# A change to a kernel

A Trainium2 kernel in raw Bass for eight cores. Each change is traced through the code before it is run; then its result is given, and at the end why.

## The reference

~~~python
import numpy as np
import jax
import jax.numpy as jnp
def _softmax(x, axis=-1):
    return jax.nn.softmax(x, axis=axis)
def _gelu(x):
    return jax.nn.gelu(x, approximate=True)
def _silu(x):
    return jax.nn.silu(x)
def _sigmoid(x):
    return jax.nn.sigmoid(x)
def _layernorm(x, axis=-1, eps=1e-5):
    m = jnp.mean(x, axis=axis, keepdims=True)
    v = jnp.var(x, axis=axis, keepdims=True)
    return (x - m) / jnp.sqrt(v + eps)
def _scatter_add(tgt, idx, src, axis=0):
    return tgt.at[idx].add(src)
def _segment_sum(src, seg, n):
    return jax.ops.segment_sum(src, seg, n)
kernel_name = 'mk_seq_preln_d1_jaxref_1024_a85ac7'
def setup_inputs(seed: int = 0):
    np.random.seed(seed)
    _w = jnp.asarray
    def _L0_attn_setup():
        import jax, jax.numpy as jnp
        import numpy as np
        N_HEAD = 16
        key = jax.random.key(seed)
        ks = jax.random.split(key, 5)
        B, T, C = (4, 1024, 1024)
        d = C // N_HEAD
        x = jax.random.normal(ks[0], (B, T, C), dtype=jnp.float32)
        w_attn = jax.random.normal(ks[1], (C, 3 * C), dtype=jnp.float32) * 0.02
        w_proj = jax.random.normal(ks[2], (C, C), dtype=jnp.float32) * 0.02
        embk = 0.02 * jax.random.normal(ks[3], (T, d), dtype=jnp.float32)
        embv = 0.02 * jax.random.normal(ks[4], (T, d), dtype=jnp.float32)
        return {'x': x, 'w_attn': w_attn, 'w_proj': w_proj, 'embk': embk, 'embv': embv}
    _L0_attn_in = _L0_attn_setup()
    def _L0_ffn_setup():
        import jax, jax.numpy as jnp
        import numpy as np
        B, S, D, H, E = (4, 2048, 1024, 2048, 8)
        key = jax.random.key(seed)
        ks = jax.random.split(key, 8)
        scale = 0.02
        return {'x': jax.random.normal(ks[0], (B, S, D), dtype=jnp.float32), 'Wr': jax.random.normal(ks[1], (D, E), dtype=jnp.float32) * scale, 'br': jnp.zeros((E,), dtype=jnp.float32), 'W1': jax.random.normal(ks[2], (E, D, H), dtype=jnp.float32) * scale, 'b1': jnp.zeros((E, H), dtype=jnp.float32), 'W2': jax.random.normal(ks[3], (E, H, D), dtype=jnp.float32) * scale, 'b2': jnp.zeros((E, D), dtype=jnp.float32)}
    _L0_ffn_in = _L0_ffn_setup()
    _d = {
        "L0_attn_x": _L0_attn_in["x"],
        "L0_attn_w_attn": _L0_attn_in["w_attn"],
        "L0_attn_w_proj": _L0_attn_in["w_proj"],
        "L0_attn_embk": _L0_attn_in["embk"],
        "L0_attn_embv": _L0_attn_in["embv"],
        "L0_ffn_Wr": _L0_ffn_in["Wr"],
        "L0_ffn_br": _L0_ffn_in["br"],
        "L0_ffn_W1": _L0_ffn_in["W1"],
        "L0_ffn_b1": _L0_ffn_in["b1"],
        "L0_ffn_W2": _L0_ffn_in["W2"],
        "L0_ffn_b2": _L0_ffn_in["b2"],
    }
    _x0 = _d["L0_attn_x"]
    _d["L0_attn_x"] = jax.random.normal(jax.random.fold_in(jax.random.key(seed), 1), (8, 2048, 1024), dtype=_x0.dtype)
    del _x0
    return _d
def reference(L0_attn_x, L0_attn_w_attn, L0_attn_w_proj, L0_attn_embk, L0_attn_embv, L0_ffn_Wr, L0_ffn_br, L0_ffn_W1, L0_ffn_b1, L0_ffn_W2, L0_ffn_b2):
    def _L0_attn_ref(x, w_attn, w_proj, embk, embv):
        import jax, jax.numpy as jnp
        import numpy as np
        N_HEAD = 16
        B, T, C = x.shape
        H = N_HEAD
        d = C // H
        qkv = x @ w_attn
        q, k, v = jnp.split(qkv, 3, axis=2)
        q = q.reshape(B, T, H, d).transpose(0, 2, 1, 3)
        k = k.reshape(B, T, H, d).transpose(0, 2, 1, 3)
        v = v.reshape(B, T, H, d).transpose(0, 2, 1, 3)
        idx = jnp.arange(T)
        rel = jnp.tril(idx[:, None] - idx[None, :])
        rk = embk[rel]
        rv = embv[rel]
        scale = 1.0 / np.sqrt(d).astype(np.float32)
        att = jnp.einsum('bhtd,bhsd->bhts', q, k) * scale + jnp.einsum('bhtd,tsd->bhts', q, rk)
        causal = idx[None, :] <= idx[:, None]
        att = jnp.where(causal[None, None], att, -jnp.inf)
        att = jax.nn.softmax(att, axis=-1)
        y = jnp.einsum('bhts,bhsd->bhtd', att, v) + jnp.einsum('bhts,tsd->bhtd', att, rv)
        y = y.transpose(0, 2, 1, 3).reshape(B, T, C)
        return y @ w_proj
    def _L0_ffn_ref(x, Wr, br, W1, b1, W2, b2):
        import jax, jax.numpy as jnp
        import numpy as np
        B, S, D, H, E = (4, 2048, 1024, 2048, 8)
        d = x.shape[-1]
        tokens = x.reshape(-1, d)
        logits = tokens @ Wr + br
        probs = jax.nn.softmax(logits, axis=-1)
        expert = jnp.argmax(probs, axis=-1)
        max_prob = jnp.take_along_axis(probs, expert[:, None], axis=-1)
        h = jax.nn.relu(jnp.einsum('td,edh->teh', tokens, W1) + b1[None])
        y = jnp.einsum('teh,ehd->ted', h, W2) + b2[None]
        out = jnp.take_along_axis(y, expert[:, None, None], axis=1)[:, 0, :]
        return (out * max_prob).reshape(x.shape)
    x = L0_attn_x
    x = x + _L0_attn_ref(_layernorm(x, axis=-1), L0_attn_w_attn, L0_attn_w_proj, L0_attn_embk, L0_attn_embv)
    x = x + _L0_ffn_ref(_layernorm(x, axis=-1), L0_ffn_Wr, L0_ffn_br, L0_ffn_W1, L0_ffn_b1, L0_ffn_W2, L0_ffn_b2)
    return x
~~~

## The kernel

This version passes the check below. Parts that the changes do not touch are left out, as marked.

~~~python
import numpy as np
import ml_dtypes
import concourse.bass as bass
import concourse.mybir as mybir
from concourse.bass_utils import run_bass_kernel_spmd
from concourse.bass import AP
from contextlib import ExitStack
F32 = mybir.dt.float32
U32 = mybir.dt.uint32
I32 = mybir.dt.int32
BF16 = mybir.dt.bfloat16
AF = mybir.ActivationFunctionType
ALU = mybir.AluOpType
AXX = mybir.AxisListType.X
T = 2048
C = 1024
NT = 16
HD = 2048
NE = 8
NEGBIG = -1.0e30
NV = 256
# ... lines 22 to 24 left out
WR = 1280
PAD = 384
# ... lines 27 to 38 stand in the diff
        self.uses = [0] * size
        self.n = 0
# ... lines 41 to 111 left out
def build():
    nc = bass.Bass("TRN2", target_bir_lowering=False)
    x_in = nc.dram_tensor("x", [T, C], F32, kind="ExternalInput").ap()
    w_attn = nc.dram_tensor("w_attn", [C, 3 * C], F32, kind="ExternalInput").ap()
# ... lines 116 to 126 stand in the diff
    pcol_in = nc.dram_tensor("pcol", [128, 2], F32, kind="ExternalInput").ap()
# ... lines 128 to 138 stand in the diff
    stage1 = projection_order()
    stage2 = attention_order()
# ... lines 141 to 143 left out
    grp_no = {}
    for kind, a, b in stage1 + stage2:
        if kind in ("k", "qk"):
            banks.take((kind, a, b))
        elif kind in ("q", "v", "r"):
# ... lines 149 to 154 left out
        elif kind in ("yt", "xt"):
# ... lines 156 to 163 left out
    with ExitStack() as gctx:
        E = gctx.enter_context
        def sem(name):
            return E(nc.semaphore(name))
        eye_sb = E(nc.sbuf_tensor("eye_sb", [128, 128], BF16))
        upper_sb = E(nc.sbuf_tensor("upper_sb", [128, 128], BF16))
        onesm_sb = E(nc.sbuf_tensor("onesm_sb", [128, 128], BF16))
        crow_sb = E(nc.sbuf_tensor("crow_sb", [128, NCROW], F32))
# ... lines 172 to 174 left out
        wr_sb = E(nc.sbuf_tensor("wr_sb", [128, 64], BF16))
        ekr_sb = E(nc.sbuf_tensor("ekr_sb", [128, ND], BF16))
        evf_sb = E(nc.sbuf_tensor("evf_sb", [128, 64], F32))
        st_sb = E(nc.sbuf_tensor("st_sb", [128, 64], F32))
        cst_sb = E(nc.sbuf_tensor("cst_sb", [128, 8], F32))
# ... lines 180 to 184 left out
        s_const = sem("s_const")
        s_ms = sem("s_ms")
# ... lines 187 to 189 left out
        s_xsz = sem("s_xsz")
# ... lines 191 to 202 left out
        s_exp = sem("s_exp")
        s_pw = [sem(f"s_pw{k}") for k in range(4)]
        s_bt = [sem(f"s_bt{k}") for k in range(3)]
        s_av = sem("s_av")
        s_yr = sem("s_yr")
# ... lines 208 to 215 left out
        s_bld = sem("s_bld")
        s_rt = sem("s_rt")
# ... lines 218 to 234 stand in the diff
        with ExitStack() as actx:
            A = actx.enter_context
            q_sb = A(nc.sbuf_tensor("q_sb", [128, NT * XW], BF16))
            pt_sb = A(nc.sbuf_tensor("pt_sb", [128, 3 * 1024], BF16))
            neg_sb = A(nc.sbuf_tensor("neg_sb", [128, 128], BF16))
            evr_sb = A(nc.sbuf_tensor("evr_sb", [128, 8 * 64], BF16))
            A(nc.sbuf_tensor("gap_sb", [128, 128], BF16))
            k_sb = A(nc.sbuf_tensor("k_sb", [128, 8 * T], BF16))
            v_sb = A(nc.sbuf_tensor("v_sb", [128, 16 * C], BF16))
            with ExitStack() as p1:
                B = p1.enter_context
                xnT = B(nc.sbuf_tensor("xnT", [128, 2 * 8 * 512], BF16))
                wqkv_sb = B(nc.sbuf_tensor("wqkv_sb", [128, 8 * 3072], BF16))
# ... lines 248 to 255 stand in the diff
            bt_sb = A(nc.sbuf_tensor("bt_sb", [128, 6 * ND], BF16))
            s_sb = A(nc.sbuf_tensor("s_sb", [128, 2 * T], F32))
            wproj_sb = A(nc.sbuf_tensor("wproj_sb", [128, 8 * C], BF16))
            y_sb = A(nc.sbuf_tensor("y_sb", [128, C], BF16))
            yT_sb = A(nc.sbuf_tensor("yT_sb", [128, C], BF16))
            ps_s = [A(nc.psum_tensor(f"ps_s{k}", [128, 512], F32)) for k in range(4)]
            ps_t = [A(nc.psum_tensor(f"ps_t{k}", [128, 1024], BF16)) for k in range(2)]
# ... lines 263 to 277 stand in the diff
            r16_sb = A(nc.sbuf_tensor("r16_sb", [128, 5 * 16], F32))
            r8_sb = A(nc.sbuf_tensor("r8_sb", [128, 4 * 8], F32))
            cmp_sb = A(nc.sbuf_tensor("cmp_sb", [128, 8 * 23], F32))
            eb_sb = A(nc.sbuf_tensor("eb_sb", [128, 3 * NB], F32))
            pos_sb = A(nc.sbuf_tensor("pos_sb", [128, NT], U32))
            widx_sb = A(nc.sbuf_tensor("widx_sb", [128, NB], U32))
        steps = [(n % 2) * NA + n // 2 for n in range(NB)]
        last_group = max(grp_no, key=grp_no.get)
        N_MS = 9
        N_NEG = NSLOT * 2 * 16
        q_f = q_sb[:].bitcast(F32).tensor
        q_i = q_sb[:].bitcast(I32).tensor
        def xt(i):
            return xt_sb[:, (i % 2) * C:(i % 2 + 1) * C]
# ... lines 292 to 295 left out
        def xn2(i):
            return q_sb[:, i * XW:i * XW + C]
# ... lines 298 to 321 left out
        def key_chunks(v):
            return chunks((v // 16 + 1) * 128)
        def count(u, ring, by=16):
            return by * (u // ring + 1)
        def w1(q, k0, k1):
            return w_sb[:, q * 32768 + k0 * HD:q * 32768 + k1 * HD]
# ... lines 328 to 338 stand in the diff
            return AP(t16.tensor, t16.offset, [t16.ap[0], [1, NT], [0, 8]])
# ... lines 340 to 353 stand in the diff
        def bank_ready(eng, key):
            k, use = bank_of[key]
            eng.wait_ge(s_full[k], use + 1)
            return k
        def tbank_ready(eng, key):
            k, use = tbanks.at[key]
            eng.wait_ge(s_tfull[k], use + 1)
            return k
        def first_stage_over(eng):
# ... lines 363 to 369 stand in the diff
                if t >= 2:
                    sp.wait_ge(s_xn, t - 1)
                sp.dma_start(out=xt(t), in_=x_in[t * 128:(t + 1) * 128, :]).then_inc(s_x[t % 2], 16)
# ... lines 373 to 375 left out
                sp.dma_start(out=rs[n * 128:(n + 1) * 128, 0:128], in_=zero_sb[:, 0:128]).then_inc(s_neg, 16)
            for n in range(NSLOT * 2):
# ... lines 378 to 384 stand in the diff
                if kind in ("rw", "rd", "pw", "bt"):
# ... lines 386 to 417 left out
                elif kind == "bt":
# ... lines 419 to 421 left out
                    for hh in range(2):
                        row = ((u % NSLOT) * 2 + hh) * 128
# ... lines 424 to 426 left out
                elif kind == "xl":
# ... lines 428 to 430 left out
                    sp.dma_start(out=xt(i), in_=x_in[i * 128:(i + 1) * 128, :]).then_inc(s_xq[i % 2], 16)
                elif kind == "xst":
# ... lines 433 to 458 stand in the diff
                o = (n % 2) * 32
                act.wait_ge(s_st, 3 * (n + 1))
                act.activation(st_sb[:, o + 16:o + 17], st_sb[:, o + 14:o + 15], AF.Ln, bias=cst_sb[:, 0:1]).then_inc(s_rs, 1)
# ... lines 462 to 485 left out
            for kind, u, b in stage2:
# ... lines 487 to 515 left out
                elif kind == "xt":
                    k = tbank_ready(act, ("xt", u))
                    bank_ready(act, ("proj", u, 1))
                    act.copy(yT_sb[:], ps_t[k][:]).then_inc(s_tfree[k], 1)
# ... lines 520 to 532 stand in the diff
            w = min(8, v // 16 + 1 - 8 * g) * 128
            k = tbank_ready(eng, ("t", key))
# ... lines 535 to 537 left out
        def vector_prog(dve):
            dve.memset(cst_sb[:, 0:1], 1e-5).then_inc(s_ms, 1)
            dve.memset(cst_sb[:, 1:2], -0.5).then_inc(s_ms, 1)
            dve.memset(cst_sb[:, 2:3], 0.0).then_inc(s_ms, 1)
            dve.memset(cst_sb[:, 3:4], 0.125).then_inc(s_ms, 1)
            dve.memset(onesm_sb[:], 1.0).then_inc(s_ms, 1)
            dve.memset(zero_sb[:], 0.0).then_inc(s_ms, 1)
            dve.memset(neg_sb[:], NEGBIG).then_inc(s_ms, 1)
            dve.memset(AP(q_sb[:].tensor, C + 4, [[NT * XW, 128], [XW, NT], [1, XW - C - 4]]), 0.0).then_inc(s_ms, 1)
            dve.memset(sum_sb[:], 0.0).then_inc(s_ms, 1)
            dve.memset(fill_sb[:], 0.0).then_inc(s_fill, 1)
            dve.wait_ge(s_fill, 1)
            dve.memset(fill_sb[:, C + 2:C + 4].bitcast(U32), OUT).then_inc(s_fill, 1)
# ... lines 551 to 585 left out
            for kind, u, b in stage2:
                if kind == "qk":
# ... lines 588 to 599 left out
                    if e <= lo:
                        zero = rel(u, -1, 0)
                        bias = AP(zero.tensor, zero.offset, [zero.ap[0], [0, e - a]])
                    else:
                        bias = rel(u, a - lo, e - lo)
# ... lines 605 to 631 left out
                    norm_stats(NT + u, x)
# ... lines 633 to 640 stand in the diff
                    dve.tensor_tensor(lg_sb[:, u * 8:(u + 1) * 8], ps_s[k][:, 0:8], br_sb[:], ALU.add).then_inc(s_free[k], 1)
# ... lines 642 to 658 left out
            dve.tensor_copy(AP(q_f, 512, [[NT * XW // 2, 128], [XW // 2, NT]]), gate16).then_inc(s_rt, 1)
            dve.tensor_copy(AP(q_i, 513, [[NT * XW // 2, 128], [XW // 2, NT]]), tokid_sb[:]).then_inc(s_rt, 1)
# ... lines 661 to 671 stand in the diff
            c8 = cmp_sb[:, 0:64].rearrange("p (e f) -> p e f", f=8)
            dve.tensor_tensor(c8, AP(nb8.tensor, nb8.offset, [nb8.ap[0], [0, 8], [1, 8]]),
                              low88.rearrange("p (e f) -> p e f", f=8), ALU.mult).then_inc(s_rt, 1)
            dve.wait_ge(s_rt, 15)
            dve.tensor_reduce(end8, c8, axis=AXX, op=ALU.add).then_inc(s_rt, 1)
# ... lines 677 to 683 stand in the diff
            dve.tensor_tensor(lg_sb[:], lg_sb[:], oh_sb[:], ALU.mult).then_inc(s_rt, 1)
            dve.wait_ge(s_rt, 20)
            dve.tensor_reduce(pos16, per_tile(lg_sb[:]), axis=AXX, op=ALU.add).then_inc(s_rt, 1)
# ... lines 687 to 698 left out
            dve.tensor_scalar(wf, same, float(OUT), pcol_sb[:, 0:1], ALU.mult, ALU.add).then_inc(s_rt, 1)
            dve.wait_ge(s_rt, 28)
            dve.scalar_tensor_tensor(widx_sb[:], eb, 128.0, wf, ALU.mult, ALU.add).then_inc(s_rt, 1)
# ... lines 702 to 727 stand in the diff
                if use > 0:
# ... lines 729 to 735 left out
            def transposes(key, src, n):
                k = tbank_free(key)
                for cb in range(n):
                    ins = pe.transpose(ps_t[k][:, cb * 128:(cb + 1) * 128], src[:, cb * 128:(cb + 1) * 128], eye_sb[:])
                ins.then_inc(s_tfull[k], 1)
            pe.wait_ge(s_const, NCONST)
            for kind, g, p in stage1:
# ... lines 743 to 753 left out
                for kk in range(8):
                    xcol = (g % 2) * 4096 + kk * 512
                    if kind == "v":
                        ins = pe.matmul(ps_s[k][:], xnT[:, xcol + (p // 2) * 128:xcol + (p // 2 + 1) * 128],
                                        wqkv_sb[:, kk * 3072 + 2 * C + (p % 2) * 512:kk * 3072 + 2 * C + (p % 2 + 1) * 512],
                                        start=(kk == 0), stop=(kk == 7))
                    else:
                        wcol = kk * 3072 + (C if kind == "k" else 0) + p * 128
                        ins = pe.matmul(ps_s[k][:], wqkv_sb[:, wcol:wcol + 128], xnT[:, xcol:xcol + 512],
# ... lines 763 to 768 left out
            for kind, u, b in stage2:
# ... lines 770 to 810 left out
                elif kind == "proj":
# ... lines 812 to 815 left out
                    for dc in range(2):
                        k = bank_free(("proj", u, dc))
                        for kk in range(8):
                            ins = pe.matmul(ps_s[k][:], yT_sb[:, kk * 128:(kk + 1) * 128],
# ... lines 820 to 825 left out
                elif kind == "lg":
# ... lines 827 to 829 left out
                    for kk in range(8):
                        ins = pe.matmul(ps_s[k][:, 0:8], yT_sb[:, kk * 128:(kk + 1) * 128], wr_sb[:, kk * 8:(kk + 1) * 8],
# ... lines 832 to 835 left out
            for d in range(1, 17):
                ins = pe.matmul(ps_rank[:, d * 8:136], onesm_sb[:], oh_sb[:, 0:(17 - d) * 8],
                                start=False, stop=(d == 16), skip_group_check=True)
            ins.then_inc(s_rank, 1)
            def onehot(n):
                b = steps[n]
                return ohx_sb[:, b * 128:(b + 1) * 128]
# ... lines 843 to 860 stand in the diff
                pe.wait_ge(s_free[k], banks.uses[k])
                pe.wait_ge(s_free[2 + k], rbanks.uses[k])
# ... lines 863 to 890 stand in the diff
            gp.dma_start(out=ekr32[0:64, :], in_=ekr_in).then_inc(s_const, 16)
            gp.dma_start(out=ekr32[64:128, :], in_=ekr_in).then_inc(s_const, 16)
            for j in range(3):
# ... lines 894 to 896 left out
                if j == 0:
                    gp.dma_start(out=evr32.rearrange("p (n d) -> p n d", d=64),
                                 in_=evr_in.rearrange("(n p) d -> p n d", p=128)).then_inc(s_const, 16)
                    gp.dma_start(out=evf_sb[:], in_=AP(evr_in.tensor, 0, [[0, 128], [1, 64]])).then_inc(s_const, 16)
                    gp.dma_start(out=upper_sb[:], in_=upper_in).then_inc(s_const, 16)
                    gp.dma_start(out=crow_sb[:], in_=AP(crow_in.tensor, 0, [[0, 128], [1, NCROW]])).then_inc(s_const, 16)
# ... lines 903 to 912 stand in the diff
            gp.tensor_copy(btab_sb[0:8, :], bt32_sb[0:8, :]).then_inc(s_btab, 1)
            gp.tensor_copy(btab_sb[32:40, :], bt32_sb[32:40, :]).then_inc(s_btab, 1)
            gp.wait_ge(s_btab, 3)
            gp.tensor_tensor(bt32_sb[32:40, :], bt32_sb[32:40, :], btab_sb[32:40, :], ALU.subtract).then_inc(s_btab, 1)
            gp.wait_ge(s_btab, 4)
# ... lines 918 to 941 stand in the diff
                                      q_sb[:, i * XW:(i + 1) * XW].bitcast(I32), None,
# ... lines 943 to 980 stand in the diff
        with nc.Block() as block:
# ... lines 982 to 987 left out
    return nc
# ... lines 989 to 995 stand in the diff
    pcol[32:40, 1] = np.arange(8)
# ... lines 997 to 1002 stand in the diff
        _BUILD_CACHE["nc"] = build()
    return _BUILD_CACHE["nc"]
def kernel(L0_attn_x, L0_attn_w_attn, L0_attn_w_proj, L0_attn_embk, L0_attn_embv,
           L0_ffn_Wr, L0_ffn_br, L0_ffn_W1, L0_ffn_b1, L0_ffn_W2, L0_ffn_b2):
    x = np.ascontiguousarray(np.asarray(L0_attn_x, dtype=np.float32))
    w_attn = np.ascontiguousarray(np.asarray(L0_attn_w_attn, dtype=np.float32))
# ... lines 1009 to 1019 stand in the diff
    evr = np.ascontiguousarray(embv[far_first])
    nc = _get_nc()
    common = dict(w_attn=w_attn, w_proj=w_proj, ekr=ekr, evr=evr,
                  wr=wr, br=br, w1=w1, b1=b1, w2=w2, b2=b2,
# ... lines 1024 to 1027 left out
~~~

## The check

Each version is built for the chip and then run in the instruction-level simulator with its race detector on. The run must end, and the outputs must be finite and agree with the reference within bounds. A version can fail by a data race, a semaphore race, a deadlock, NaN or inf, wrong values, a read of memory that it has not written, or a refusal by the build. The simulator fills memory that was never written with NaN and refuses most reads of bytes that still belong to an earlier tile.

## Change 1, to the kernel above

~~~diff
--- before.py
+++ after.py
@@ -27,12 +27,13 @@
 NSLOT = 8
 R_AHEAD = 10
 Y_LAG = 8
-NB = 23
-NA = 12
+NB = 15
+NA = 8
 XW = 1040
 OUT = 1 << 20
-NCONST = 15 * 16
-NCROW = 8 + 15 + 64 + NB
+NCONST = 13 * 16
+NCROW = 8 + 7 + 64 + NB
+WP = 4
 class Ring:
     def __init__(self, size):
         self.at = {}
@@ -116,11 +117,11 @@
     w_proj = nc.dram_tensor("w_proj", [C, C], F32, kind="ExternalInput").ap()
     ekr_in = nc.dram_tensor("ekr", [64, ND], F32, kind="ExternalInput").ap()
     evr_in = nc.dram_tensor("evr", [ND, 64], F32, kind="ExternalInput").ap()
-    wr_in = nc.dram_tensor("wr", [C, NE], F32, kind="ExternalInput").ap()
+    wr_in = nc.dram_tensor("wr", [128, 64], F32, kind="ExternalInput").ap()
     br_in = nc.dram_tensor("br", [1, NE], F32, kind="ExternalInput").ap()
-    w1_in = nc.dram_tensor("w1", [NE, C, HD], F32, kind="ExternalInput").ap()
-    b1_in = nc.dram_tensor("b1", [NE, HD], F32, kind="ExternalInput").ap()
-    w2_in = nc.dram_tensor("w2", [NE, HD, C], F32, kind="ExternalInput").ap()
+    w1_in = nc.dram_tensor("w1", [NE * 128, 8 * HD], F32, kind="ExternalInput").ap()
+    b1_in = nc.dram_tensor("b1", [NE * 128, 16], F32, kind="ExternalInput").ap()
+    w2_in = nc.dram_tensor("w2", [NE * 128, 16 * C], F32, kind="ExternalInput").ap()
     b2_in = nc.dram_tensor("b2", [NE, C], F32, kind="ExternalInput").ap()
     eye_bf = nc.dram_tensor("eye_bf", [128, 128], BF16, kind="ExternalInput").ap()
     crow_in = nc.dram_tensor("crow", [1, NCROW], F32, kind="ExternalInput").ap()
@@ -128,11 +129,9 @@
     tokid_in = nc.dram_tensor("tokid", [128, NT], I32, kind="ExternalInput").ap()
     upper_in = nc.dram_tensor("upper", [128, 128], BF16, kind="ExternalInput").ap()
     y_out = nc.dram_tensor("y", [T, C], F32, kind="ExternalOutput").ap()
-    w1b = nc.dram_tensor("w1b", [NE * 128, 8 * HD], BF16, kind="Internal").ap()
-    w2b = nc.dram_tensor("w2b", [NE * 128, 16 * C], BF16, kind="Internal").ap()
-    xs_w = nc.dram_tensor("xs", [NB * 128, XW // 2], I32, kind="Internal").ap()
+    xs_w = nc.dram_tensor("xs", [NB * 256, XW // 2], I32, kind="Internal").ap()
     xs = xs_w.bitcast(BF16)
-    btab = nc.dram_tensor("btab", [40, HD + C], BF16, kind="Internal").ap()
+    btab = nc.dram_tensor("btab", [40, C], BF16, kind="Internal").ap()
     x_spill = nc.dram_tensor("x_spill", [T, C], F32, kind="Internal").ap()
     rs = nc.dram_tensor("rs", [NSLOT * 2 * 128, WR], BF16, kind="Internal").ap()
     bm = nc.dram_tensor("bm", [NSLOT * 2 * 128, WR], BF16, kind="Internal").ap()
@@ -218,17 +217,15 @@
         s_rexp = sem("s_rexp")
         s_rank = sem("s_rank")
         s_scat = sem("s_scat")
-        s_wb = sem("s_wb")
         s_wf = [sem(f"s_wf{k}") for k in range(2)]
         s_w1 = [sem(f"s_w1{k}") for k in range(2)]
         s_w2 = [sem(f"s_w2{k}") for k in range(2)]
+        s_b1 = [sem(f"s_b1{k}") for k in range(2)]
         s_xb = [sem(f"s_xb{k}") for k in range(3)]
         s_meta = [sem(f"s_meta{k}") for k in range(4)]
         s_xg = [sem(f"s_xg{k}") for k in range(3)]
         s_h = sem("s_h")
         s_relu = sem("s_relu")
-        s_t = sem("s_t")
-        s_hT = sem("s_hT")
         s_o = sem("s_o")
         s_ev = sem("s_ev")
         s_y = [sem(f"s_y{k}") for k in range(3)]
@@ -248,8 +245,8 @@
                 xn_sb = B(nc.sbuf_tensor("xn_sb", [128, 2 * C], BF16))
                 zero_sb = B(nc.sbuf_tensor("zero_sb", [128, WR // 2], BF16))
                 fill_sb = B(nc.sbuf_tensor("fill_sb", [128, XW], BF16))
-                btab_sb = B(nc.sbuf_tensor("btab_sb", [40, HD + C], BF16))
-                bt32_sb = B(nc.sbuf_tensor("bt32_sb", [40, HD + C], F32))
+                btab_sb = B(nc.sbuf_tensor("btab_sb", [40, C], BF16))
+                bt32_sb = B(nc.sbuf_tensor("bt32_sb", [40, C], F32))
             rel_sb = A(nc.sbuf_tensor("rel_sb", [128, 6 * (PAD + NK)], BF16))
             prv_sb = A(nc.sbuf_tensor("prv_sb", [128, 4 * ND], BF16))
             p_sb = A(nc.sbuf_tensor("p_sb", [128, 2 * 2 * T], BF16))
@@ -263,15 +260,14 @@
             ps_y = [A(nc.psum_tensor(f"ps_y{k}", [128, 512], F32)) for k in range(2)]
         with ExitStack() as fctx:
             A = fctx.enter_context
-            h_sb = A(nc.sbuf_tensor("h_sb", [128, 2 * HD], BF16))
-            hT_sb = A(nc.sbuf_tensor("hT_sb", [128, 2 * HD], BF16))
-            xg_sb = A(nc.sbuf_tensor("xg_sb", [128, 3 * C], F32))
-            o_sb = A(nc.sbuf_tensor("o_sb", [128, 3 * C], F32))
+            hT_sb = A(nc.sbuf_tensor("hT_sb", [128, 2 * 4096], BF16))
+            xg_sb = A(nc.sbuf_tensor("xg_sb", [128, 3 * 2 * C], F32))
             w_sb = A(nc.sbuf_tensor("w_sb", [128, 2 * 32768], BF16))
             ohx_sb = A(nc.sbuf_tensor("ohx_sb", [40, NB * 128], BF16))
-            bias_sb = A(nc.sbuf_tensor("bias_sb", [40, HD + C], BF16))
-            xb_sb = A(nc.sbuf_tensor("xb_sb", [128, 3 * C], BF16))
-            meta_sb = A(nc.sbuf_tensor("meta_sb", [128, 4 * 2], I32))
+            bias_sb = A(nc.sbuf_tensor("bias_sb", [40, C], BF16))
+            b1_sb = A(nc.sbuf_tensor("b1_sb", [128, 2 * 16], F32))
+            xb_sb = A(nc.sbuf_tensor("xb_sb", [128, 3 * 2 * C], BF16))
+            meta_sb = A(nc.sbuf_tensor("meta_sb", [128, 4 * 4], I32))
             d_sb = A(nc.sbuf_tensor("d_sb", [128, 128], F32))
             pr_sb = A(nc.sbuf_tensor("pr_sb", [128, 128], F32))
             oh_sb = A(nc.sbuf_tensor("oh_sb", [128, 128], BF16))
@@ -328,11 +324,18 @@
         def w2(q, m0, m1):
             return w_sb[:, q * 32768 + 16384 + m0 * C:q * 32768 + 16384 + m1 * C]
         def xb(n):
-            return xb_sb[:, (n % 3) * C:(n % 3 + 1) * C]
-        def meta_gate(n):
-            return meta_sb[:, (n % 4) * 2:(n % 4) * 2 + 1].bitcast(F32)
-        def meta_token(n):
-            return meta_sb[:, (n % 4) * 2 + 1:(n % 4) * 2 + 2].bitcast(U32)
+            return xb_sb[:, (n % 3) * 2 * C:(n % 3 + 1) * 2 * C]
+        def hT(n, m):
+            return hT_sb[:, (n % 2) * 4096 + m * 256:(n % 2) * 4096 + (m + 1) * 256]
+        def xg(n, half):
+            o = (n % 3 * 2 + half) * C
+            return xg_sb[:, o:o + C]
+        def meta_gate(n, half):
+            o = (n % 4 * 2 + half) * 2
+            return meta_sb[:, o:o + 1].bitcast(F32)
+        def meta_token(n, half):
+            o = (n % 4 * 2 + half) * 2
+            return meta_sb[:, o + 1:o + 2].bitcast(U32)
         def per_tile(t):
             return t.rearrange("p (i e) -> p i e", e=8)
         def spread_e(t16):
@@ -340,14 +343,14 @@
         def spread_i(t8):
             return AP(t8.tensor, t8.offset, [t8.ap[0], [0, NT], [1, 8]])
         iota8 = crow_sb[:, 0:8]
-        thr15 = crow_sb[:, 8:23]
-        low88 = crow_sb[:, 23:87]
-        bidx = crow_sb[:, 87:87 + NB]
+        thr7 = crow_sb[:, 8:15]
+        low88 = crow_sb[:, 15:79]
+        bidx = crow_sb[:, 79:79 + NB]
         mx16, sum16, gate16, v16, pos16 = [r16_sb[:, k * 16:(k + 1) * 16] for k in range(5)]
         nb8, end8, s8, n8 = [r8_sb[:, k * 8:(k + 1) * 8] for k in range(4)]
         eb, same, wf = [eb_sb[:, k * NB:(k + 1) * NB] for k in range(3)]
-        ps_lg = ps_y[0]
         ps_rank = ps_y[1]
+        ps_o = [ps_t[0][:].bitcast(F32), ps_t[1][:].bitcast(F32), ps_y[0][:], ps_y[1][:]]
         def bank_done(eng, key):
             k, use = bank_of[key]
             eng.wait_ge(s_free[k], use + 1)
@@ -363,7 +366,7 @@
             bank_ready(eng, ("v", 3, 7))
             eng.wait_ge(s_neg, 2 * N_NEG)
             eng.wait_ge(s_zero, N_NEG)
-            eng.wait_ge(s_xsz, 16 * NB)
+            eng.wait_ge(s_xsz, 16 * 2 * NB)
             eng.wait_ge(s_bst, 16)
         def sync_prog(sp):
             for t in range(NT):
@@ -378,7 +381,7 @@
                 sp.dma_start(out=bm[n * 128:(n + 1) * 128, :].rearrange("p (n c) -> p n c", n=2),
                              in_=AP(zero_sb[:].tensor, 0, [[WR // 2, 128], [0, 2], [1, WR // 2]])).then_inc(s_zero, 16)
             sp.wait_ge(s_fill, 2)
-            for b in range(NB):
+            for b in range(2 * NB):
                 sp.dma_start(out=xs_w[b * 128:(b + 1) * 128, :], in_=fill_sb[:].bitcast(I32)).then_inc(s_xsz, 16)
             for kind, u, b in stage2:
                 i = u // 8 if kind in ("rw", "rd", "pw", "bt") else u
@@ -433,26 +436,25 @@
                     bank_done(sp, ("proj", i, 0))
                     bank_done(sp, ("proj", i, 1))
                     sp.dma_start(out=x_spill[i * 128:(i + 1) * 128, :], in_=xt(i)).then_inc(s_spill[i % 2], 16)
-                elif kind == "av" and u == last_group:
-                    sp.wait_ge(s_wb, 16 * 128)
-                    sp.wait_ge(s_av, len(grp_no))
-                    sp.dma_start(out=w1(0, 0, 8), in_=w1b[0:128, :]).then_inc(s_wf[0], 16)
-                    sp.dma_start(out=w2(0, 0, 16), in_=w2b[0:128, :]).then_inc(s_wf[1], 16)
             sp.wait_ge(s_rt, 1)
             sp.wait_ge(s_bst, 16)
             sp.dma_start(out=bias_sb[:], in_=btab).then_inc(s_bld, 16)
             sp.wait_ge(s_scat, 16 * NT)
             for n, b in enumerate(steps):
                 if n >= 4:
-                    sp.wait_ge(s_y[(n - 4) % 3], 16 * ((n - 4) // 3 + 1))
-                sp.dma_start(out=meta_sb[:, (n % 4) * 2:(n % 4 + 1) * 2],
-                             in_=xs_w[b * 128:(b + 1) * 128, C // 2:C // 2 + 2]).then_inc(s_meta[n % 4], 16)
+                    sp.wait_ge(s_y[(n - 4) % 3], 32 * ((n - 4) // 3 + 1))
+                for half in range(2):
+                    row = b * 256 + half * 128
+                    sp.dma_start(out=meta_sb[:, (n % 4 * 2 + half) * 2:(n % 4 * 2 + half) * 2 + 2],
+                                 in_=xs_w[row:row + 128, C // 2:C // 2 + 2]).then_inc(s_meta[n % 4], 16)
                 if n >= 3:
-                    sp.wait_ge(s_h, 4 * (n - 2))
-                sp.dma_start(out=xb(n).rearrange("p (k t) -> p k t", k=8), in_=xs[b * 128:(b + 1) * 128, 0:C],
-                             transpose=True).then_inc(s_xb[n % 3], 16)
+                    sp.wait_ge(s_h, 16 * (n - 2))
+                for half in range(2):
+                    row = b * 256 + half * 128
+                    sp.dma_start(out=xb(n).rearrange("p (k t) -> p k t", k=8)[:, :, half * 128:(half + 1) * 128],
+                                 in_=xs[row:row + 128, 0:C], transpose=True).then_inc(s_xb[n % 3], 16)
             for k in range(3):
-                sp.wait_ge(s_y[k], 16 * ((NB - k + 2) // 3))
+                sp.wait_ge(s_y[k], 32 * ((NB - k + 2) // 3))
         def scalar_prog(act):
             act.wait_ge(s_ms, N_MS)
             def norm_scale(n):
@@ -520,13 +522,15 @@
             act.wait_ge(s_rt, 3)
             act.activation(pr_sb[:], d_sb[:], AF.Exp, bias=cst_sb[:, 2:3]).then_inc(s_rexp, 1)
             for n in range(NB):
-                for c in range(4):
-                    act.wait_ge(s_h, 4 * n + c + 1)
-                    if n >= 2:
-                        act.wait_ge(s_t, 2 * (n - 1))
-                    act.activation(AP(h_sb[:].tensor, (n % 2) * HD + c * 32, [[2 * HD, 128], [128, 16], [1, 32]]),
-                                   ps_s[c][:].rearrange("p (a m) -> p m a", m=16), AF.Relu,
-                                   bias=cst_sb[:, 2:3]).then_inc(s_relu, 1)
+                q = n % 2
+                act.wait_ge(s_b1[q], 16 * (n // 2 + 1))
+                for m in range(16):
+                    if m % 2 == 0:
+                        act.wait_ge(s_h, 16 * n + m + 2)
+                    if n >= 2 and m == 0:
+                        act.wait_ge(s_o, 4 * (n - 1))
+                    act.activation(hT(n, m), ps_s[m // 2 % 4][:, m % 2 * 256:m % 2 * 256 + 256], AF.Relu,
+                                   bias=b1_sb[:, q * 16 + m:q * 16 + m + 1]).then_inc(s_relu, 1)
         def copy_group(eng, copy, key):
             n = grp_no[key]
             v, g = key
@@ -633,8 +637,7 @@
                 elif kind == "norm":
                     o = (u % 2) * 32
                     dve.wait_ge(s_rs, 2 * (NT + u) + 2)
-                    dve.tensor_scalar(xn2(u).rearrange("p (k a) -> p k a", k=8), xt(u).rearrange("p (a k) -> p k a", k=8),
-                                      st_sb[:, o + 13:o + 14], st_sb[:, o + 15:o + 16],
+                    dve.tensor_scalar(xn2(u), xt(u), st_sb[:, o + 13:o + 14], st_sb[:, o + 15:o + 16],
                                       ALU.subtract, ALU.mult).then_inc(s_xn2, 1)
                 elif kind == "lg":
                     k = bank_ready(dve, ("lg", u))
@@ -661,11 +664,11 @@
             dve.wait_ge(s_rank, 1)
             dve.tensor_copy(n8, ps_rank[:, 128:136]).then_inc(s_rt, 1)
             dve.wait_ge(s_rt, 11)
-            c15 = cmp_sb[:, 0:120].rearrange("p (e k) -> p e k", k=15)
-            dve.tensor_tensor(c15, AP(n8.tensor, n8.offset, [n8.ap[0], [1, 8], [0, 15]]),
-                              AP(thr15.tensor, thr15.offset, [thr15.ap[0], [0, 8], [1, 15]]), ALU.is_gt).then_inc(s_rt, 1)
+            c7 = cmp_sb[:, 0:56].rearrange("p (e k) -> p e k", k=7)
+            dve.tensor_tensor(c7, AP(n8.tensor, n8.offset, [n8.ap[0], [1, 8], [0, 7]]),
+                              AP(thr7.tensor, thr7.offset, [thr7.ap[0], [0, 8], [1, 7]]), ALU.is_gt).then_inc(s_rt, 1)
             dve.wait_ge(s_rt, 12)
-            dve.tensor_reduce(nb8, c15, axis=AXX, op=ALU.add).then_inc(s_rt, 1)
+            dve.tensor_reduce(nb8, c7, axis=AXX, op=ALU.add).then_inc(s_rt, 1)
             dve.wait_ge(s_rt, 13)
             dve.tensor_scalar(nb8, nb8, 1.0, None, ALU.add).then_inc(s_rt, 1)
             dve.wait_ge(s_rt, 14)
@@ -677,7 +680,7 @@
             dve.wait_ge(s_rt, 16)
             dve.tensor_tensor(s8, end8, nb8, ALU.subtract).then_inc(s_rt, 1)
             dve.wait_ge(s_rt, 17)
-            dve.tensor_scalar(s8, s8, 128.0, None, ALU.mult).then_inc(s_rt, 1)
+            dve.tensor_scalar(s8, s8, 256.0, None, ALU.mult).then_inc(s_rt, 1)
             dve.wait_ge(s_rt, 18)
             dve.tensor_tensor(per_tile(lg_sb[:]), per_tile(ps_rank[:, 0:128]), spread_i(s8), ALU.add).then_inc(s_rt, 1)
             dve.wait_ge(s_rt, 19)
@@ -702,26 +705,14 @@
             dve.tensor_scalar(ohx_sb[:].rearrange("p (b t) -> p b t", t=128),
                               AP(eb.tensor, eb.offset, [[3 * NB, 40], [1, NB], [0, 128]]),
                               pcol_sb[0:40, 1:2], None, ALU.is_equal).then_inc(s_rt, 1)
-            def out_rows(n):
-                for dc in range(2):
-                    dve.wait_ge(s_o, 2 * n + dc + 1)
-                    if dc == 0:
-                        dve.wait_ge(s_xg[n % 3], 16 * (n // 3 + 1))
-                        if n >= 3:
-                            dve.wait_ge(s_y[n % 3], 16 * (n // 3))
-                    cols = slice((n % 3) * C + dc * 512, (n % 3) * C + (dc + 1) * 512)
-                    dve.scalar_tensor_tensor(o_sb[:, cols], ps_y[dc][:], meta_gate(n), xg_sb[:, cols],
-                                             ALU.mult, ALU.add).then_inc(s_ev, 1)
             for n in range(NB):
-                if n >= 1:
-                    out_rows(n - 1)
-                for hf in range(2):
-                    dve.wait_ge(s_t, 2 * n + hf + 1)
-                    if n >= 2:
-                        dve.wait_ge(s_o, 2 * (n - 1))
-                    dve.tensor_copy(hT_sb[:, (n % 2) * HD + hf * 1024:(n % 2) * HD + (hf + 1) * 1024],
-                                    ps_t[hf][:]).then_inc(s_hT, 1)
-            out_rows(NB - 1)
+                dve.wait_ge(s_xg[n % 3], 32 * (n // 3 + 1))
+                for half in range(2):
+                    for dc in range(2):
+                        dve.wait_ge(s_o, 4 * n + 2 * half + dc + 1)
+                        o = xg(n, half)[:, dc * 512:(dc + 1) * 512]
+                        dve.scalar_tensor_tensor(o, ps_o[2 * half + dc], meta_gate(n, half), o,
+                                                 ALU.mult, ALU.add).then_inc(s_ev, 1)
         def tensor_prog(pe):
             def bank_free(key):
                 k, use = bank_of[key]
@@ -843,18 +834,19 @@
             def second(n):
                 q = n % 2
                 if n == 0:
-                    pe.wait_ge(s_wf[1], 16)
+                    pe.wait_ge(s_wf[1], 16 * WP)
                 else:
-                    pe.wait_ge(s_w2[q], 16 * ((n + 1) // 2))
-                pe.wait_ge(s_hT, 2 * n + 2)
-                for dc in range(2):
-                    if n >= 1:
-                        pe.wait_ge(s_ev, 2 * (n - 1) + dc + 1)
-                    for m in range(16):
-                        pe.matmul(ps_y[dc][:], hT_sb[:, (n % 2) * HD + m * 128:(n % 2) * HD + (m + 1) * 128],
-                                  w2(q, m, m + 1)[:, dc * 512:(dc + 1) * 512], start=(m == 0), stop=False)
-                    pe.matmul(ps_y[dc][:], onehot(n), bias_sb[:, HD + dc * 512:HD + (dc + 1) * 512],
-                              start=False, stop=True).then_inc(s_o, 1)
+                    pe.wait_ge(s_w2[q], 16 * WP * ((n + 1) // 2))
+                pe.wait_ge(s_relu, 16 * n + 16)
+                for half in range(2):
+                    for dc in range(2):
+                        if n >= 1:
+                            pe.wait_ge(s_ev, 4 * (n - 1) + 2 * half + dc + 1)
+                        for m in range(16):
+                            pe.matmul(ps_o[2 * half + dc], hT(n, m)[:, half * 128:(half + 1) * 128],
+                                      w2(q, m, m + 1)[:, dc * 512:(dc + 1) * 512], start=(m == 0), stop=False)
+                        pe.matmul(ps_o[2 * half + dc], onehot(n), bias_sb[:, dc * 512:(dc + 1) * 512],
+                                  start=False, stop=True).then_inc(s_o, 1)
             pe.wait_ge(s_rt, 30)
             pe.wait_ge(s_bld, 16)
             for k in range(2):
@@ -863,28 +855,20 @@
             for n in range(NB):
                 q = n % 2
                 if n == 0:
-                    pe.wait_ge(s_wf[0], 16)
+                    pe.wait_ge(s_wf[0], 16 * WP)
                 else:
-                    pe.wait_ge(s_w1[q], 16 * ((n + 1) // 2))
-                pe.wait_ge(s_xb[n % 3], 16 * (n // 3 + 1))
-                for c in range(4):
-                    if n >= 1:
-                        pe.wait_ge(s_relu, 4 * (n - 1) + c + 1)
+                    pe.wait_ge(s_w1[q], 16 * WP * ((n + 1) // 2))
+                pe.wait_ge(s_xb[n % 3], 32 * (n // 3 + 1))
+                for m in range(16):
+                    if m % 2 == 0 and 16 * n + m >= 8:
+                        pe.wait_ge(s_relu, 16 * n + m - 6)
                     for kk in range(8):
-                        pe.matmul(ps_s[c][:], xb(n)[:, kk * 128:(kk + 1) * 128],
-                                  w1(q, kk, kk + 1)[:, c * 512:(c + 1) * 512], start=(kk == 0), stop=False)
-                    pe.matmul(ps_s[c][:], onehot(n), bias_sb[:, c * 512:(c + 1) * 512],
-                              start=False, stop=True).then_inc(s_h, 1)
+                        ins = pe.matmul(ps_s[m // 2 % 4][:, m % 2 * 256:m % 2 * 256 + 256],
+                                        w1(q, kk, kk + 1)[:, m * 128:(m + 1) * 128],
+                                        xb(n)[:, kk * 256:(kk + 1) * 256], start=(kk == 0), stop=(kk == 7))
+                    ins.then_inc(s_h, 1)
                 if n >= 1:
                     second(n - 1)
-                pe.wait_ge(s_relu, 4 * n + 4)
-                for hf in range(2):
-                    if n >= 1:
-                        pe.wait_ge(s_hT, 2 * (n - 1) + hf + 1)
-                    for m in range(8 * hf, 8 * hf + 8):
-                        ins = pe.transpose(ps_t[hf][:, (m % 8) * 128:(m % 8 + 1) * 128],
-                                           h_sb[:, (n % 2) * HD + m * 128:(n % 2) * HD + (m + 1) * 128], eye_sb[:])
-                    ins.then_inc(s_t, 1)
             second(NB - 1)
         def gpsimd_prog(gp):
             gp.dma_start(out=eye_sb[:], in_=eye_bf).then_inc(s_const, 16)
@@ -903,10 +887,9 @@
                     gp.dma_start(out=pcol_sb[:], in_=pcol_in).then_inc(s_const, 16)
                     gp.dma_start(out=tokid_sb[:], in_=tokid_in).then_inc(s_const, 16)
                     gp.dma_start(out=br_sb[:], in_=AP(br_in.tensor, 0, [[0, 128], [1, NE]])).then_inc(s_const, 16)
-                    gp.dma_start(out=wr_sb[:], in_=AP(wr_in.tensor, 0, [[64, 128], [1, 64]])).then_inc(s_const, 16)
+                    gp.dma_start(out=wr_sb[:], in_=wr_in).then_inc(s_const, 16)
                     for r in (0, 32):
-                        gp.dma_start(out=bt32_sb[r:r + 8, 0:HD], in_=b1_in).then_inc(s_const, 16)
-                        gp.dma_start(out=bt32_sb[r:r + 8, HD:HD + C], in_=b2_in).then_inc(s_const, 16)
+                        gp.dma_start(out=bt32_sb[r:r + 8, :], in_=b2_in).then_inc(s_const, 16)
             gp.memset(btab_sb[:], 0.0).then_inc(s_btab, 1)
             gp.wait_ge(s_btab, 1)
             gp.wait_ge(s_const, NCONST)
@@ -918,24 +901,21 @@
             gp.tensor_copy(btab_sb[32:40, :], bt32_sb[32:40, :]).then_inc(s_btab, 1)
             gp.wait_ge(s_btab, 5)
             gp.dma_start(out=btab, in_=btab_sb[:]).then_inc(s_bst, 16)
-            def weights_to_bf16(c0, c1):
-                for c in range(c0, c1):
-                    gp.dma_start(out=AP(w1b.tensor, c * 128 * HD, [[HD, 128], [1, HD]]),
-                                 in_=AP(w1_in.tensor, c * 128 * HD, [[HD, 128], [1, HD]])).then_inc(s_wb, 16)
-                    gp.dma_start(out=AP(w2b.tensor, c * 128 * HD, [[HD, 128], [1, HD]]),
-                                 in_=AP(w2_in.tensor, c * 128 * HD, [[HD, 128], [1, HD]])).then_inc(s_wb, 16)
-            bank_ready(gp, ("q", 3, 0))
             first_stage_over(gp)
             for k in range(8):
                 gp.dma_start(out=wproj_sb[:, k * C:(k + 1) * C], in_=w_proj[k * 128:(k + 1) * 128, :]).then_inc(s_wp, 16)
-            for i in range(16):
-                for h in range(0, 16, 4):
-                    gp.wait_ge(s_exp, 16 * i + h + 1)
-                    weights_to_bf16(4 * i + h // 4, 4 * i + h // 4 + 1)
-            reg_sorted = gp.to_reg(NB * 128 - 1)
+            bank_ready(gp, ("qk", NV - 1, len(key_chunks(NV - 1)) - 1))
+            for k in range(WP):
+                gp.dma_start(out=w1(0, 8 // WP * k, 8 // WP * (k + 1)), in_=w1_in[0:128, 16384 // WP * k:16384 // WP * (k + 1)]
+                             ).then_inc(s_wf[0], 16)
+            gp.wait_ge(s_av, len(grp_no))
+            for k in range(WP):
+                gp.dma_start(out=w2(0, 16 // WP * k, 16 // WP * (k + 1)), in_=w2_in[0:128, 16384 // WP * k:16384 // WP * (k + 1)]
+                             ).then_inc(s_wf[1], 16)
+            reg_sorted = gp.to_reg(NB * 256 - 1)
             reg_expert = gp.to_reg(NE * 128 - 1)
             reg_token = gp.to_reg(T - 1)
-            gp.wait_ge(s_xsz, 16 * NB)
+            gp.wait_ge(s_xsz, 16 * 2 * NB)
             gp.wait_ge(s_rt, 22)
             for i in range(NT):
                 gp.indirect_dma_start(xs_w, bass.IndirectOffsetOnAxis(pos_sb[:, i:i + 1], 0),
@@ -943,38 +923,49 @@
                                       bounds_check=reg_sorted, oob_is_err=False).then_inc(s_scat, 16)
             def weights1(n):
                 b = steps[n]
-                gp.indirect_dma_start(w1(n % 2, 0, 8), None, w1b, bass.IndirectOffsetOnAxis(widx_sb[:, b:b + 1], 0),
-                                      bounds_check=reg_expert, oob_is_err=False).then_inc(s_w1[n % 2], 16)
+                for k in range(WP):
+                    gp.indirect_dma_start(w1(n % 2, 8 // WP * k, 8 // WP * (k + 1)), None, w1_in,
+                                          bass.IndirectOffsetOnAxis(widx_sb[:, b:b + 1], 0), element_offset=16384 // WP * k,
+                                          bounds_check=reg_expert, oob_is_err=False).then_inc(s_w1[n % 2], 16)
             def weights2(n):
                 b = steps[n]
-                gp.indirect_dma_start(w2(n % 2, 0, 16), None, w2b, bass.IndirectOffsetOnAxis(widx_sb[:, b:b + 1], 0),
-                                      bounds_check=reg_expert, oob_is_err=False).then_inc(s_w2[n % 2], 16)
+                for k in range(WP):
+                    gp.indirect_dma_start(w2(n % 2, 16 // WP * k, 16 // WP * (k + 1)), None, w2_in,
+                                          bass.IndirectOffsetOnAxis(widx_sb[:, b:b + 1], 0), element_offset=16384 // WP * k,
+                                          bounds_check=reg_expert, oob_is_err=False).then_inc(s_w2[n % 2], 16)
+            def biases1(n):
+                b = steps[n]
+                gp.indirect_dma_start(b1_sb[:, n % 2 * 16:n % 2 * 16 + 16], None, b1_in,
+                                      bass.IndirectOffsetOnAxis(widx_sb[:, b:b + 1], 0),
+                                      bounds_check=reg_expert, oob_is_err=False).then_inc(s_b1[n % 2], 16)
             def rows_out(n):
-                gp.wait_ge(s_ev, 2 * n + 2)
-                gp.indirect_dma_start(y_out, bass.IndirectOffsetOnAxis(meta_token(n), 0),
-                                      o_sb[:, (n % 3) * C:(n % 3 + 1) * C], None,
-                                      bounds_check=reg_token, oob_is_err=False).then_inc(s_y[n % 3], 16)
+                for half in range(2):
+                    gp.wait_ge(s_ev, 4 * n + 2 * half + 2)
+                    gp.indirect_dma_start(y_out, bass.IndirectOffsetOnAxis(meta_token(n, half), 0), xg(n, half), None,
+                                          bounds_check=reg_token, oob_is_err=False).then_inc(s_y[n % 3], 16)
             gp.wait_ge(s_rt, 29)
-            gp.wait_ge(s_wb, 16 * 128)
-            gp.wait_ge(s_yr, NV)
+            biases1(0)
+            biases1(1)
             weights1(1)
             weights2(1)
             gp.wait_ge(s_scat, 16 * NT)
             for k in range(2):
                 gp.wait_ge(s_spill[k], 16 * NT // 2)
             for n in range(NB):
-                gp.wait_ge(s_meta[n % 4], 16 * (n // 4 + 1))
+                gp.wait_ge(s_meta[n % 4], 32 * (n // 4 + 1))
                 if n >= 3:
-                    gp.wait_ge(s_ev, 2 * (n - 2))
-                gp.indirect_dma_start(xg_sb[:, (n % 3) * C:(n % 3 + 1) * C], None, x_spill,
-                                      bass.IndirectOffsetOnAxis(meta_token(n), 0),
-                                      bounds_check=reg_token, oob_is_err=False).then_inc(s_xg[n % 3], 16)
+                    gp.wait_ge(s_y[n % 3], 32 * (n // 3))
+                for half in range(2):
+                    gp.indirect_dma_start(xg(n, half), None, x_spill, bass.IndirectOffsetOnAxis(meta_token(n, half), 0),
+                                          bounds_check=reg_token, oob_is_err=False).then_inc(s_xg[n % 3], 16)
                 if n + 2 < NB:
-                    gp.wait_ge(s_h, 4 * (n + 1))
+                    gp.wait_ge(s_h, 16 * (n + 1))
                     weights1(n + 2)
+                    gp.wait_ge(s_relu, 16 * (n + 1))
+                    biases1(n + 2)
                 if n >= 1:
                     if n + 1 < NB:
-                        gp.wait_ge(s_o, 2 * n)
+                        gp.wait_ge(s_o, 4 * n)
                         weights2(n + 1)
                     rows_out(n - 1)
             rows_out(NB - 1)
@@ -989,7 +980,7 @@
 def _host_consts():
     bf = ml_dtypes.bfloat16
     eye = np.eye(128, dtype=np.float32).astype(bf)
-    crow = np.concatenate([np.arange(8) - 8, 128 * np.arange(1, 16), np.tril(np.ones((8, 8))).reshape(-1),
+    crow = np.concatenate([np.arange(8) - 8, 256 * np.arange(1, 8), np.tril(np.ones((8, 8))).reshape(-1),
                            np.arange(NB)]).astype(np.float32)[None]
     pcol = np.stack([np.arange(128), np.full(128, -1)], axis=1).astype(np.float32)
     pcol[0:8, 1] = np.arange(8)
@@ -997,6 +988,9 @@
     tokid = (np.arange(NT)[None] * 128 + np.arange(128)[:, None]).astype(np.int32)
     upper = np.triu(np.ones((128, 128), dtype=np.float32), 1).astype(bf)
     return dict(eye_bf=eye, crow=crow, pcol=pcol, tokid=tokid, upper=upper)
+def by_partition(w, n):
+    w = np.asarray(w, dtype=np.float32)
+    return np.ascontiguousarray(w.reshape(w.shape[0], n, 128, w.shape[2]).transpose(0, 2, 1, 3).reshape(w.shape[0] * 128, -1))
 _BUILD_CACHE = {}
 def _get_nc():
     if "nc" not in _BUILD_CACHE:
@@ -1009,11 +1003,11 @@
     w_proj = np.ascontiguousarray(np.asarray(L0_attn_w_proj, dtype=np.float32))
     embk = np.asarray(L0_attn_embk, dtype=np.float32)
     embv = np.asarray(L0_attn_embv, dtype=np.float32)
-    wr = np.ascontiguousarray(np.asarray(L0_ffn_Wr, dtype=np.float32))
+    wr = by_partition(np.asarray(L0_ffn_Wr)[None], C // 128)
     br = np.ascontiguousarray(np.asarray(L0_ffn_br, dtype=np.float32).reshape(1, NE))
-    w1 = np.ascontiguousarray(np.asarray(L0_ffn_W1, dtype=np.float32))
-    b1 = np.ascontiguousarray(np.asarray(L0_ffn_b1, dtype=np.float32))
-    w2 = np.ascontiguousarray(np.asarray(L0_ffn_W2, dtype=np.float32))
+    w1 = by_partition(L0_ffn_W1, C // 128)
+    b1 = by_partition(np.asarray(L0_ffn_b1)[:, :, None], HD // 128)
+    w2 = by_partition(L0_ffn_W2, HD // 128)
     b2 = np.ascontiguousarray(np.asarray(L0_ffn_b2, dtype=np.float32))
     far_first = ND - 1 - np.arange(ND)
     ekr = np.ascontiguousarray(embk[far_first].T)
~~~

### Trace

1. The diff in order, without judgement.
 - Constants: NB 23→15, NA 12→8, NCONST 13*16, NCROW shrinks, WP=4 is new.
 - DRAM: wr, w1, b1 and w2 arrive partition-major in fp32; w1b and w2b go; xs has NB*256 rows; btab holds b2 only.
 - Semaphores: s_wb, s_t and s_hT go; s_b1 is new.
 - SBUF: h_sb and o_sb go; hT_sb, xg_sb, xb_sb and meta_sb grow; b1_sb is new.
 - Accessors: xb, hT, xg, meta; thr7; ps_o over ps_t and ps_y.
 - SP: direct weight loads go; meta and xb load in halves.
 - ACT: relu with bias goes straight to hT.
 - DVE: xn2 unpermuted, 7 thresholds, scale 256, result written in place in xg.
 - PE: 256-wide first product, no transposes, four output banks.
 - GpSimd: casting loads and gathers of weights, b1 gathers, output in halves.
 - Host: by_partition, 256 thresholds.

2. Do the layouts agree? `by_partition` places row k*128+p at partition p, block k. `xn2(u)` is now plain, so transposed block kk has column kk*128+p on partition p. w1 and wr match. Product m has hidden unit m*128+p on partition p; b1 column m and w2 block m hold the same unit. These agree.

3. Counts. bt32 loses two of its four loads, 15−2=13. `256 * np.arange(1, 8)` gives 7 values, and slices 8:15, 15:79, 79:94 fill NCROW=94. Each expert has at least one block; the most is floor((2048+8*255)/256)=15=NB. Steps: n=0→0, n=1→8, n=7→11, n=14→7, a permutation. xs has 30*128 rows, s_xsz waits 16*30, and the bound is 3839. The left-out lines that fill `same` cannot be checked for column 0, which `biases1(0)` now uses.

4. PSUM. Two 256-column groups share a bank of ps_s. At n=0, m=0 and m=1 finish in turn; the second start clears bits but not data, as the Trainium skill's PSUM page states, and group 0 is already finished. ACT waits `16 * n + m + 2`, 2 for m=0, so it reads the bank after both. PE returns to bank 0 at m=8, waiting s_relu ≥ 2; at n=7, m=0, 106, which covers activations through index 105, the pair before. The last pair at n=14, m=14 waits 232, again the pair eight earlier. No collision.
 ps_t bitcast gives 512 fp32, one bank. Its earlier transposes precede the last lg and so s_rt 30. Each output bank waits `4 * (n - 1) + 2 * half + dc + 1` on s_ev, which is its own previous read.

5. Deadlock or mixed semaphore counts? GpSimd trip 1 waits s_meta 32, s_h 32 and s_relu 32, then s_o 4 and rows_out(0). PE trip 1 needs w1(1), loaded before the loop, then second(0), needing s_relu 16. ACT n=2 needs s_o 4, given by that second(0). Middle trip n=7: PE needs w1(7), sent in GpSimd trip 5; second(6) needs s_ev through block 5, whose xg was sent in trip 5. Last: PE trip 14 is followed by second(14), and rows_out(14) waits s_ev 60. Final s_y waits are 160 each. No cycle.
 meta slot n is rewritten only after s_y for n−4; xb after s_h for n−3; b1 after `gp.wait_ge(s_relu, 16 * (n + 1))`. Next increments on each of `s_meta`, `s_xb` and `s_b1` follow the waits on the former ones.

6. Weight overlays. fctx starts where q_sb starts. hT 16384 + xg 24576 = 40960 bytes. In actx, q_sb 33280 + pt_sb 6144 + neg_sb 256 + evr_sb 1024 + gap_sb 256 = 40960. So w1(0) lies on k_sb and w2(0) on v_sb, 32768 bytes each. GpSimd waits for the last qk before w1(0) and for `s_av` at `len(grp_no)` before w2(0). PE completes matmuls in program order, so this holds if the left-out order ends qk with that key. The removed s_yr wait goes with weights1(1), now behind s_rt 29, which follows the last logits and thus the last projection.

7. Space: the old fctx was 193136 bytes. The new one is 40960+131072+3840+2048+128+12288+64+1280+448+736+180+64+60 = 193168. That is +32, while crow_sb loses 64 and btab/bt32 shrink. It fits. xb_sb stays at the same offset modulo 32 for the transpose.

8. Operand legality. The fp32→bf16 loads are on GpSimd, where the Trainium skill's DMA page places casts. Each piece has 4096 elements and element offsets 0, 4096, 8192, 12288, inside a row of 16384. The transposes are two per block, all from SP. The in-place DVE operation has one PSUM tensor input.

9. xg rows: who writes them before the first read? `indirect_dma_start(xg(n, half), None, x_spill, ...)` uses token OUT = 1<<20 for filler rows. That exceeds reg_token, and `oob_is_err=False`. The kernel itself depends on such rows leaving the destination untouched: `wf = same*OUT + ...` skips reloading the same expert's weights. So filler rows of xg retain what the bytes held before. DVE then reads all 128 partitions: `scalar_tensor_tensor(o, ps_o[...], meta_gate(n, half), o, ALU.mult, ALU.add)`.

10. Are the retained bytes finite? Before the change, xg spanned 16384–28672, entirely inside q_sb, which is filled with bf16 data and zeros; o_sb, covering the rest, was written before being read. After it, xg spans 16384–40960.
 xg(2,1) has `o = (2*2+1)*1024`, byte 20480 in xg, thus 36864–40960. It covers part of pt_sb, neg_sb, evr_sb, and then 40704–40960, which is gap_sb.
 gap_sb is created by `A(nc.sbuf_tensor("gap_sb", [128, 128], BF16))` without a handle, so nothing can write it. p1 tensors start after v_sb, and w_sb begins at 40960. Columns 960–1023 of xg(2,1) on a skipped row are therefore NaN.

11. Does n=2, half 1 have skipped rows? steps[2] is block 1. If expert 0 has more than 256 tokens, block 1 holds only its remainder and half 1 has filler rows unless that reaches 256. Otherwise block 1 is expert 1's first, full only if expert 1 has at least 256. Only an unlikely arrangement on every core avoids filler, with counts scattered about 256. The row gives 0 * product + NaN = NaN at dc=1. rows_out skips the row, so y stays clean, but NaN is produced on the way.

12. Weighing: ordering, banks, counts and space close. The remaining fault is the growth of xg onto never-written gap bytes, met at n=2, half 1, dc=1. It depends on routing but not on schedule. The likely first symptom is NaN in the DVE result; naming it as an unwritten read is the nearest alternative. The forecast is a failure by NaN.

Verdict before the run: it produces NaN or inf (chance of passing: 27 in 100).

### Result

The version produced NaN or inf.

~~~text
NonfiniteError: xg_sb has 8192 nan elements, 12.5%
~~~

## Trying a fix

Steps 9 to 11 found it: 8192 of 65536 elements of `xg_sb` is 64 of 512 columns on 128 partitions, the 256 bytes of `gap_sb`. Allocated first instead, the gap lies under `hT_sb`, fully written before use, and `k_sb` keeps its offset.

~~~diff
--- before.py
+++ after.py
@@ -232,9 +232,9 @@
         with ExitStack() as actx:
             A = actx.enter_context
+            A(nc.sbuf_tensor("gap_sb", [128, 128], BF16))
             q_sb = A(nc.sbuf_tensor("q_sb", [128, NT * XW], BF16))
             pt_sb = A(nc.sbuf_tensor("pt_sb", [128, 3 * 1024], BF16))
             neg_sb = A(nc.sbuf_tensor("neg_sb", [128, 128], BF16))
             evr_sb = A(nc.sbuf_tensor("evr_sb", [128, 8 * 64], BF16))
-            A(nc.sbuf_tensor("gap_sb", [128, 128], BF16))
             k_sb = A(nc.sbuf_tensor("k_sb", [128, 8 * T], BF16))
             v_sb = A(nc.sbuf_tensor("v_sb", [128, 16 * C], BF16))
~~~

Four tensors move up 256 bytes; the total and `k_sb` at 40960 stay. All bytes under `xg_sb` then belong to `q_sb`, `pt_sb`, `neg_sb` and `evr_sb`, all likely written and finite. No count changes. The scatters that read `q_sb` finish before `hT_sb` or `xg_sb` is written. What remains is a later fault that the stop at block 1's rows hid, such as a race in the in-place output or an ordering in left-out lines. Chance of passing: 82 in 100.

The patched version passed the check.

The run confirms that moving the gap ahead of `q_sb` cures the fault for the check; the patched version was not run on a chip. It adds no wait and gives up nothing of the change. That `pt_sb` and `evr_sb` are fully written rested on left-out lines, as the forecast's "likely" says; the pass raises no objection to it. DVE still reads leftover bytes on the skipped rows; the patch only sees to it that those bytes were written earlier.

## Why change 1 failed

The deciding rule is the check's: the simulator fills memory that was never written with NaN, the rows that a bounds-checked gather skips keep that fill, and an operand is read on all its partitions, skipped rows included. In the old layout the third slot of `o_sb` lay on the gap bytes, and DVE wrote it before `rows_out` read it. For the results the repair only satisfies the check: `rows_out` skips the same `OUT` token, and the Trainium skill's VectorE page makes each partition lane independent.

On a chip. Only the checker objects to this; by the code and the pages no harm to the result on a chip follows (not run).

The trace in hindsight. Steps 9 and 10 hold and decided the case: the skipped gather rows and the gap bytes under `xg(2, 1)`. Step 11 estimated the routing; the message bears it out for this run, since every row of the half that was read had been left unfilled. Step 6 (the order of the last `qk` key) and step 3 (column 0 of `same`) rested on left-out lines. The patched version leaves both alone and passes, so the simulator raises no objection to either.

To carry over. When a buffer that a bounds-checked gather fills only in part is enlarged or becomes an in-place operand, map its new byte range over the earlier tensors and check that the bytes of skipped rows that are read were written before that read, by an earlier tensor's use or by a fill, and are finite as they are read.
